# A change to a kernel

A Trainium2 kernel in raw Bass. Each change is traced through the code before it is run; then its result is given, and at the end why.

## The inputs

The reference program's inputs, by name, type and shape:

~~~text
dense_ctx: float32 [512, 16]
ids: int32 [512, 32]
tbl_0: float32 [125000, 32]
tbl_1: float32 [125000, 32]
tbl_2: float32 [1250, 32]
tbl_3: float32 [125000, 32]
tbl_4: float32 [1250, 32]
tbl_5: float32 [1250, 32]
tbl_6: float32 [1000, 32]
tbl_7: float32 [1250, 32]
tbl_8: float32 [1000, 32]
tbl_9: float32 [12500, 32]
tbl_10: float32 [1250, 32]
tbl_11: float32 [125000, 32]
tbl_12: float32 [1000, 32]
tbl_13: float32 [125000, 32]
tbl_14: float32 [125000, 32]
tbl_15: float32 [125000, 32]
tbl_16: float32 [1000, 32]
tbl_17: float32 [1000, 32]
tbl_18: float32 [12500, 32]
tbl_19: float32 [1000, 32]
tbl_20: float32 [1250, 32]
tbl_21: float32 [1000, 32]
tbl_22: float32 [1000, 32]
tbl_23: float32 [1000, 32]
tbl_24: float32 [1000, 32]
tbl_25: float32 [1000, 32]
tbl_26: float32 [1250, 32]
tbl_27: float32 [12500, 32]
tbl_28: float32 [1250, 32]
tbl_29: float32 [1000, 32]
tbl_30: float32 [1000, 32]
tbl_31: float32 [1250, 32]
W_top1: float32 [272, 512]
b_top1: float32 [512]
W_top2: float32 [512, 256]
b_top2: float32 [256]
W_top3: float32 [256, 1]
L0_rec_W0: float32 [1024, 128]
L0_rec_W1: float32 [4096, 128]
~~~

## The kernel

This version passes the check below. Lines that stand in the diff are not repeated here, as marked.

~~~python
from contextlib import ExitStack
import concourse.bass as bass
from concourse import mybir
FP32 = mybir.dt.float32
INT32 = mybir.dt.int32
ALU = mybir.AluOpType
ACT = mybir.ActivationFunctionType
P = 128
B, F, D = 512, 32, 32
J = 128
CTX = 16
N1, N2 = 512, 256
T = B // P
# ... lines 14 to 29 stand in the diff
    with ExitStack() as ctx:
        def sbuf(name, shape, dt=FP32):
            return ctx.enter_context(nc.sbuf_tensor(name, shape, dt))
        def sem(name):
# ... lines 34 to 61 stand in the diff
        top2 = sbuf("top2", [P, M1, N2])
        top3 = sbuf("top3", [P, M2])
        bias1 = sbuf("bias1", [P, M1])
# ... lines 65 to 84 stand in the diff
        blocks_cleared = sem("blocks_cleared")
        gathered = sem("gathered")
        rows_turned = sem("rows_turned")
        fields_ready = sem("fields_ready")
        blocks_ready = sem("blocks_ready")
        pairs_ready = sem("pairs_ready")
        squares_ready = sem("squares_ready")
        w0_turned = sem("w0_turned")
# ... lines 93 to 108 stand in the diff
        wide_packed = sem("wide_packed")
        x_summed = sem("x_summed")
        x_saved = sem("x_saved")
        h1_summed = sem("h1_summed")
        h1_ready = sem("h1_ready")
        h2_summed = sem("h2_summed")
        h2_ready = sem("h2_ready")
        y_summed = sem("y_summed")
# ... lines 117 to 136 stand in the diff
                    (top1[:, :, :], w_top1[0:2 * J, :].rearrange("(k p) n -> p k n", p=P)),
                    (top1_ctx[:, :], w_top1[2 * J:2 * J + CTX, :]),
                    (top2[:, :, :], w_top2.rearrange("(k p) n -> p k n", p=P)),
                    (top3[:, :], w_top3.rearrange("(k p) n -> p (k n)", p=P)),
                    (bias1[:, :], b_top1.rearrange("(k p) -> p k", p=P)),
                    (bias2[:, :], b_top2.rearrange("(k p) -> p k", p=P)),
                ):
                    sp.dma_start(dst, src).then_inc(tower_loaded, 16)
            with sp.Fori(0, T) as t:
                sp.wait_ge(quad_saved_act, t * NQ + NQ)
# ... lines 147 to 153 stand in the diff
            sp.wait_ge(y_stored, 16)
        @block.gpsimd
        def _(pool):
            nc.gpsimd.memset(ident[:, :], 0.0).then_inc(ident_cleared, 1)
            pool.wait_ge(ident_cleared, 1)
            nc.gpsimd.affine_select(out=ident[:, :], in_=ident[:, :], compare_op=ALU.not_equal, fill=1.0,
                                    base=0, pattern=[[-1, P]], channel_multiplier=1).then_inc(ident_ready, 1)
            pool.wait_ge(ids_loaded, 16)
            for t in range(T):
                if t:
                    pool.wait_ge(rows_turned, t)
                for f in range(F):
                    pool.indirect_dma_start(rows[:, f * D:(f + 1) * D], None, tables[f],
                                            bass.IndirectOffsetOnAxis(idx[:, t, f:f + 1], 0)
                                            ).then_inc(gathered, 16)
# ... lines 169 to 297 stand in the diff
                for i in range(m):
# ... lines 299 to 309 stand in the diff
            def save_x(t):
                act.wait_ge(x_summed, t + 1)
                nc.scalar.copy(inter[:, :, :], ps_x).then_inc(x_saved, 1)
            act.wait_ge(tower_loaded, 16 * 7)
            form_squares(0)
            for k in range(NQ):
                save_quad(0, k)
            with act.Fori(1, T) as t:
                form_squares(t)
# ... lines 319 to 327 stand in the diff
            def mm(*args, **kw):
# ... lines 329 to 378 stand in the diff
                    pe.wait_ge(squares_ready, 2 * (t + 1))
                if k % (NQ // 2) == 0:
                    pe.wait_ge(pairs_ready, 2 * t + 1 + k // (NQ // 2))
                if not first:
                    pe.wait_ge(quad_saved_act, t * NQ + k - 1)
                    pe.wait_ge(quad_saved_dve, t * NQ + k - 1)
# ... lines 385 to 410 stand in the diff
                        mm(ps_h1[:, m, :], top1[:, 0, cols], inter[:, 0, :], start=True, stop=False)
                        mm(ps_h1[:, m, :], top1[:, 1, cols], inter[:, 1, :], start=False, stop=False)
# ... lines 413 to 440 stand in the diff
    import concourse.bacc as bacc
    from concourse.bass_utils import run_bass_kernel_spmd
    nc = bacc.Bacc("TRN2", target_bir_lowering=False, num_devices=1)
    arrays = {}
    def dram(name):
        a = np.ascontiguousarray(inputs[name])
        arrays["in_" + name] = a
        return nc.dram_tensor("in_" + name, a.shape, mybir.dt.from_np(a.dtype), kind="ExternalInput").ap()
    tables = [dram(f"tbl_{f}") for f in range(F)]
    args = {name: dram(name) for name in ("dense_ctx", "ids", "W_top1", "b_top1", "W_top2", "b_top2", "W_top3",
                                          "L0_rec_W0", "L0_rec_W1")}
    out = nc.dram_tensor("out", (B, 1), FP32, kind="ExternalOutput").ap()
    build(nc, args["dense_ctx"], args["ids"], tables, args["W_top1"], args["b_top1"], args["W_top2"],
          args["b_top2"], args["W_top3"], args["L0_rec_W0"], args["L0_rec_W1"], out)
    result = run_bass_kernel_spmd(nc, [arrays], core_ids=[0])
    return result.results[0]["out"]
~~~

## The check

Each version is built for the chip and then run in the instruction-level simulator with its race detector on. The run must end, and the outputs must be finite and agree with the reference within bounds. A version can fail by a data race, a semaphore race, a deadlock, NaN or inf, wrong values, a read of memory that it has not written, or a refusal by the build. The simulator fills memory that was never written with NaN and refuses most reads of bytes that still belong to an earlier tile.

## Change 1, to the kernel above

~~~diff
--- before.py
+++ after.py
@@ -14,16 +14,18 @@
 Q = P // D
 G = P // Q
 HALF = F // 2
-S = HALF // 2
-PAIRS = HALF * (HALF - 1) // 2
-ROW = S * HALF
-WRAP = HALF + S
+F4 = F // 4
+NEXT = F4 // 2
+WRAP = F4 + NEXT
+NEAR = 4 * F4 * (F4 - 1) // 2
+SQ = F4 * F4
+FAR = 2 * SQ
+PAIRS = NEAR + FAR
 CROSS = HALF * HALF
-FW = CROSS + F
+LW = SQ + CROSS + F
 BANK = 512
 QUAD = BANK // P
 NQ = G // QUAD
-F8 = F // Q
 HPB = BANK // J
 M1, M2 = N1 // P, N2 // P
 def build(nc, dense_ctx, ids, tables, w_top1, b_top1, w_top2, b_top2, w_top3, w0, w1, out):
@@ -34,28 +36,33 @@
             return ctx.enter_context(nc.semaphore(name))
         idx = sbuf("idx", [P, T, F], INT32)
         rows = sbuf("rows", [P, F * D])
-        fields = sbuf("fields", [P, 2, WRAP, G])
+        fields = sbuf("fields", [P, 4, WRAP, G])
         diag_blocks = sbuf("diag_blocks", [P, G, Q, F])
-        pairs = sbuf("pairs", [P, G, 2, ROW])
+        pairs = sbuf("pairs", [P, G, PAIRS])
         squares = sbuf("squares", [P, G * 2 * F])
         squares_v = squares[:, :].rearrange("p (g k f) -> p g k f", g=G, k=2)
-        sums = sbuf("sums", [P, 2 * F * P + 2 * F8 * P + F * P])
-        at = 2 * F * P
-        tri = sums[:, 0:at].rearrange("p (c h x) -> p c h x", c=2, h=F)
-        packed = sums[:, at:at + 2 * F8 * P].rearrange("p (k f x) -> p k f x", k=2, f=F8)
-        at += 2 * F8 * P
+        sums = sbuf("sums", [P, (F + HALF + 2 * F4 + F) * P])
+        at = F * P
+        near = sums[0:NEAR, 0:at].rearrange("p (h x) -> p h x", h=F)
+        far = sums[:, at:at + HALF * P].rearrange("p (h x) -> p h x", h=HALF)
+        at += HALF * P
+        packed = sums[:, at:at + 2 * F4 * P].rearrange("p (k f x) -> p k f x", k=2, f=F4)
+        at += 2 * F4 * P
         wide = sums[0:2 * F, at:at + F * P].rearrange("p (h x) -> p h x", h=F)
-        moved = sums[:, at:at + F * P].rearrange("p (c h r) -> p c h r", c=2, h=HALF)
-        left = sums[:, 0:F * FW].rearrange("p (h w) -> p h w", h=F)
-        sq_cols = sums[:, F * FW:F * FW + F8 * P].rearrange("p (f r) -> p f r", f=F8)
         w1_sb = sbuf("w1_sb", [P, F, J])
-        w0_sb = sbuf("w0_sb", [P, F8, J])
+        w0_sb = sbuf("w0_sb", [P, F4, J])
         w0_t = squares[:, 0:F * F].rearrange("p (a c) -> p a c", a=F)
-        w0_wrap = squares[:, F * F:F * F + F * WRAP].rearrange("p (k a c) -> p k a c", k=2, a=HALF)
-        w_pair = sbuf("w_pair", [P, 2, ROW])
-        w_cross = sbuf("w_cross", [P, FW])
-        v_pair = sbuf("v_pair", [P, 2, F, J])
-        v_square = sbuf("v_square", [P, F8, J])
+        w0_wrap = squares[:, F * F:F * F + F * WRAP].rearrange("p (u a c) -> p u a c", u=4, a=F4)
+        w_near = sbuf("w_near", [P, NEAR])
+        w_rest = sbuf("w_rest", [P, FAR + CROSS + F])
+        v_near = sbuf("v_near", [P, F, J])
+        v_far = sbuf("v_far", [P, HALF, J])
+        v_square = sbuf("v_square", [P, F4, J])
+        moved_near = sbuf("moved_near", [P, F, NEAR])
+        late = sbuf("late", [P, F4 * P])
+        moved_far = [part.rearrange("p (h r) -> p h r", h=F4)
+                     for part in (sums[:, F * LW:F * LW + F4 * P], late[:, :])]
+        moved_square = squares[:, 0:F4 * P].rearrange("p (f r) -> p f r", f=F4)
         ident = sbuf("ident", [P, P])
         top1 = sbuf("top1", [P, 2, N1])
         top1_ctx = sbuf("top1_ctx", [CTX, N1])
@@ -65,20 +72,39 @@
         bias2 = sbuf("bias2", [P, M2])
         dense = sbuf("dense", [P, T, CTX])
         dense_t = sbuf("dense_t", [CTX, T, P])
-        inter = sbuf("inter", [P, 2, P])
-        hid1 = sbuf("hid1", [P, M1, P])
-        hid2 = sbuf("hid2", [P, M2, P])
+        inter = late[:, 0:2 * P].rearrange("p (k x) -> p k x", k=2)
+        hid1 = late[:, 2 * P:(2 + M1) * P].rearrange("p (m x) -> p m x", m=M1)
+        hid2 = late[:, (2 + M1) * P:(2 + M1 + M2) * P].rearrange("p (m x) -> p m x", m=M2)
         y_row = sbuf("y_row", [1, B])
         psum = ctx.enter_context(nc.psum_tensor("psum", [P, 8, BANK], FP32))
         quad_banks = [[psum[:, 2 * kind + n, :].rearrange("p (x h) -> p h x", h=F) for n in range(2)]
                       for kind in range(3)]
         ps_x = psum[:, 6, 0:2 * P].rearrange("p (k x) -> p k x", k=2)
-        ps_h2 = psum[:, 6, 2 * P:4 * P].rearrange("p (m x) -> p m x", m=M2)
         ps_h1 = psum[:, 7, :].rearrange("p (m x) -> p m x", m=M1)
-        ps_y = psum[0:1, 7, 0:P]
+        ps_h2 = psum[:, 7, 0:M2 * P].rearrange("p (m x) -> p m x", m=M2)
+        ps_y = psum[0:1, 7, M2 * P:(M2 + 1) * P]
+        def view(flat, start, *dims):
+            return bass.AP(flat.tensor, flat.offset + start, [flat.ap[0], *dims])
+        def left_at(h, a, c):
+            a, c = min(a, c), max(a, c)
+            second = h >= HALF
+            if a < HALF <= c:
+                at = SQ + a * HALF + c - HALF
+            elif c < HALF:
+                at = a * F4 + c - F4
+            else:
+                at = SQ + CROSS + F + (a - HALF) * F4 + c - HALF - F4
+            return h * LW + at - second * SQ
+        def squares_at(h):
+            return h * LW + SQ + CROSS - (h >= HALF) * SQ
+        def others(quarter):
+            half = quarter // 2
+            return ((4 * half + 1 - quarter) * F4, F4), ((1 - half) * HALF, HALF)
+        def near_row(s, quarter, i):
+            return (s - 1) * F + quarter * (F4 if s < NEXT else F4 // 2) + i
         ids_loaded = sem("ids_loaded")
         w0_loaded = sem("w0_loaded")
-        w1_loaded = sem("w1_loaded")
+        w1_loaded = [sem(f"w1_loaded{n}") for n in range(4)]
         tower_loaded = sem("tower_loaded")
         ident_cleared = sem("ident_cleared")
         ident_ready = sem("ident_ready")
@@ -93,16 +119,22 @@
         w0_t_saved = sem("w0_t_saved")
         dense_turned = sem("dense_turned")
         dense_saved = sem("dense_saved")
+        w_rest_ready = sem("w_rest_ready")
         w0_wrapped = sem("w0_wrapped")
-        w_cross_ready = sem("w_cross_ready")
-        w_pair_ready = sem("w_pair_ready")
+        w_near_ready = sem("w_near_ready")
+        near_cleared = sem("near_cleared")
         left_formed = sem("left_formed")
         left_saved = sem("left_saved")
-        moved_ready = sem("moved_ready")
+        moved_far_ready = sem("moved_far_ready")
+        moved_near_ready = sem("moved_near_ready")
         squares_copied = sem("squares_copied")
-        sq_cols_ready = sem("sq_cols_ready")
+        moved_square_ready = sem("moved_square_ready")
         v_formed = sem("v_formed")
         v_saved = sem("v_saved")
+        v_turned = sem("v_turned")
+        v_added = sem("v_added")
+        v_square_turned = sem("v_square_turned")
+        v_square_saved = sem("v_square_saved")
         quad_formed = sem("quad_formed")
         quad_saved_act = sem("quad_saved_act")
         quad_saved_dve = sem("quad_saved_dve")
@@ -117,20 +149,18 @@
         y_saved = sem("y_saved")
         y_stored = sem("y_stored")
         block = ctx.enter_context(nc.Block())
-        NV = 2 * F // HPB + 2
+        NF, NN = HALF // HPB, F // HPB
         PACKS = 16 * 2 * Q
-        def v_order(k):
-            n = HALF // HPB
-            step, k = divmod(k, 2 * n)
-            half, k = divmod(k, n)
-            return half, ((half + step) % 2) * HALF + k * HPB
+        w0_v = w0.rearrange("(r f c) j -> r c f j", r=Q, f=F4)
         @block.sync
         def _(sp):
             sp.dma_start(idx[:, :, :], ids.rearrange("(t p) f -> p t f", p=P)).then_inc(ids_loaded, 16)
-            w0_v = w0.rearrange("(r f c) j -> r c f j", r=Q, f=F8)
-            for r in range(Q):
+            for r in (0, 1):
                 sp.dma_start(w0_sb[r * F:(r + 1) * F, :, :], w0_v[r]).then_inc(w0_loaded, 16)
-            sp.dma_start(w1_sb[:, :, :], w1.rearrange("(h m) j -> m h j", m=J)).then_inc(w1_loaded, 16)
+            w1_v = w1.rearrange("(h m) j -> m h j", m=J)
+            for n in range(4):
+                part = slice(n * F4, (n + 1) * F4)
+                sp.dma_start(w1_sb[:, part, :], w1_v[:, part, :]).then_inc(w1_loaded[n], 16)
             with nc.allow_non_contiguous_dma(reason="a few hundred biases"):
                 for dst, src in (
                     (dense[:, :, :], dense_ctx.rearrange("(t p) c -> p t c", p=P)),
@@ -147,7 +177,7 @@
                 for kind in range(2):
                     for r in range(Q):
                         sp.dma_start(packed[r * F:(r + 1) * F, kind, :, :],
-                                     wide[kind * F:(kind + 1) * F, r * F8:(r + 1) * F8, :]
+                                     wide[kind * F:(kind + 1) * F, r * F4:(r + 1) * F4, :]
                                      ).then_inc(wide_packed, 16)
             sp.wait_ge(y_saved, T)
             sp.dma_start(out.rearrange("b o -> o b"), y_row[:, :]).then_inc(y_stored, 16)
@@ -169,129 +199,169 @@
         @block.vector
         def _(dve):
             nc.vector.memset(diag_blocks[:, :, :, :], 0.0).then_inc(blocks_cleared, 1)
+            nc.vector.memset(moved_near[:, :, :], 0.0).then_inc(near_cleared, 1)
             dve.wait_ge(w0_t_saved, 1)
             swapped = w0_t.rearrange("p a c -> p c a")
-            nc.vector.tensor_tensor(
-                w_cross[:, 0:CROSS].rearrange("p (a c) -> p a c", a=HALF),
-                w0_t[:, 0:HALF, HALF:F], swapped[:, 0:HALF, HALF:F], ALU.add)
-            nc.vector.tensor_copy(w_cross[:, CROSS:FW], squares[:, 0:F * F:F + 1]).then_inc(w_cross_ready, 1)
-            for half in range(2):
-                own = slice(half * HALF, (half + 1) * HALF)
-                first = slice(half * HALF, half * HALF + S)
-                nc.vector.tensor_tensor(w0_wrap[:, half, :, 0:HALF], w0_t[:, own, own], swapped[:, own, own],
-                                        ALU.add)
-                last = nc.vector.tensor_tensor(w0_wrap[:, half, :, HALF:WRAP], w0_t[:, own, first],
-                                               swapped[:, own, first], ALU.add)
+            for at, first, second in ((0, (0, F4), (F4, HALF)), (SQ, (0, HALF), (HALF, F)),
+                                      (SQ + CROSS + F, (HALF, HALF + F4), (HALF + F4, F))):
+                a, c = slice(*first), slice(*second)
+                n = (a.stop - a.start) * (c.stop - c.start)
+                nc.vector.tensor_tensor(w_rest[:, at:at + n].rearrange("p (a c) -> p a c", a=a.stop - a.start),
+                                        w0_t[:, a, c], swapped[:, a, c], ALU.add)
+            nc.vector.tensor_copy(w_rest[:, SQ + CROSS:SQ + CROSS + F], squares[:, 0:F * F:F + 1]
+                                  ).then_inc(w_rest_ready, 1)
+            quarter_step = (F4 * (F + 1), 4)
+            for at, n in ((0, F4), (F4, NEXT)):
+                last = nc.vector.tensor_tensor(
+                    w0_wrap[:, :, :, at:at + n], view(squares[:, :], 0, quarter_step, (F, F4), (1, n)),
+                    view(squares[:, :], 0, quarter_step, (1, F4), (F, n)), ALU.add)
             last.then_inc(w0_wrapped, 1)
             dve.wait_ge(w0_wrapped, 1)
+            for s in range(1, NEXT + 1):
+                n = F4 if s < NEXT else F4 // 2
+                start = near_row(s, 0, 0)
+                last = nc.vector.tensor_copy(
+                    w_near[:, start:start + 4 * n].rearrange("p (u i) -> p u i", u=4),
+                    view(squares[:, :], F * F + s, (F4 * WRAP, 4), (WRAP + 1, n)))
+            last.then_inc(w_near_ready, 1)
+            left = sums[:, 0:F * LW]
+            def left_view(h, a, c, steps):
+                here = left_at(h, a, c)
+                return view(left, here, *((left_at(h + x, a + y, c + z) - here, n) for (x, y, z), n in steps))
+            dve.wait_ge(near_cleared, 1)
             for half in range(2):
-                for s in range(1, S + 1):
-                    start = F * F + half * HALF * WRAP + s
-                    last = nc.vector.tensor_copy(w_pair[:, half, (s - 1) * HALF:s * HALF],
-                                                 squares[:, start:start + (HALF - 1) * (WRAP + 1) + 1:WRAP + 1])
-            last.then_inc(w_pair_ready, 1)
-            dve.wait_ge(left_saved, F // 2)
-            for half in range(2):
-                other, third = (HALF, 1) if half == 0 else (1, HALF)
-                base = half * HALF * FW
-                def products(i, k, n):
-                    start = base + i * FW + k * other
-                    step = FW + other
-                    v = sums[:, start:start + n * step].rearrange("p (i w) -> p w i", w=step)
-                    return v[:, 0:(HALF - 1) * third + 1:third, :]
-                for s in range(1, S + 1):
-                    for i, j, n in ((0, s, HALF - s), (HALF - s, 0, s)):
-                        last = nc.vector.tensor_tensor(
-                            moved[:, half, :, (s - 1) * HALF + i:(s - 1) * HALF + i + n],
-                            products(i, j, n), products(j, i, n), ALU.add)
-            last.then_inc(moved_ready, 1)
+                dve.wait_ge(left_saved, (half + 1) * F // 4)
+                i, j, c = half * HALF, half * HALF + F4, (1 - half) * HALF
+                for n in range(2):
+                    dst = moved_far[n][:, :, half * SQ:(half + 1) * SQ].rearrange("p h (i j) -> p h i j", i=F4)
+                    last = nc.vector.tensor_tensor(
+                        dst,
+                        left_view(i, j, c + n * F4, (((0, 0, 1), F4), ((1, 0, 0), F4), ((0, 1, 0), F4))),
+                        left_view(j, i, c + n * F4, (((0, 0, 1), F4), ((0, 1, 0), F4), ((1, 0, 0), F4))), ALU.add)
+                last.then_inc(moved_far_ready, 1)
+                for quarter in (2 * half, 2 * half + 1):
+                    for s in range(1, NEXT + 1):
+                        runs = ((0, s, F4 - s), (F4 - s, 0, s)) if s < NEXT else ((0, s, s),)
+                        for i, j, n in runs:
+                            row = near_row(s, quarter, i)
+                            i, j = i + quarter * F4, j + quarter * F4
+                            for c, nc_ in others(quarter):
+                                last = nc.vector.tensor_tensor(
+                                    moved_near[:, c:c + nc_, row:row + n],
+                                    left_view(i, j, c, (((0, 0, 1), nc_), ((1, 1, 0), n) if n > 1 else ((0, 0, 0), 1))),
+                                    left_view(j, i, c, (((0, 0, 1), nc_), ((1, 1, 0), n) if n > 1 else ((0, 0, 0), 1))),
+                                    ALU.add)
+                last.then_inc(moved_near_ready, 1)
             for r in range(Q):
-                last = nc.vector.tensor_copy(
-                    sq_cols[:, :, r * F:(r + 1) * F], left[:, r * F8:(r + 1) * F8, CROSS:FW])
+                last = nc.vector.tensor_copy(moved_square[:, :, r * F:(r + 1) * F],
+                                             view(left, squares_at(r * F4), (LW, F4), (1, F)))
             last.then_inc(squares_copied, 1)
             dve.wait_ge(squares_copied, 1)
             for r in range(Q):
-                half = 1 - r * F8 // HALF
-                other, third = (HALF, 1) if half == 0 else (1, HALF)
-                h0 = r * F8 % HALF
-                start = half * HALF * FW + h0 * third
-                v = sums[:, start:start + HALF * (FW + other)].rearrange("p (i w) -> p w i", w=FW + other)
-                cols = sq_cols[:, :, r * F + half * HALF:r * F + (half + 1) * HALF]
-                last = nc.vector.tensor_tensor(cols, cols, v[:, 0:(F8 - 1) * third + 1:third, :], ALU.add)
-            last.then_inc(sq_cols_ready, 1)
+                for i, n in others(r):
+                    cols = moved_square[:, :, r * F + i:r * F + i + n]
+                    last = nc.vector.tensor_tensor(
+                        cols, cols, left_view(i, i, r * F4, (((0, 0, 1), F4), ((1, 1, 0), n))), ALU.add)
+            last.then_inc(moved_square_ready, 1)
+            def add_moved(k):
+                dve.wait_ge(v_saved, k + 1)
+                dve.wait_ge(v_turned, k + 1)
+                if k < NF:
+                    v, turned = v_far[:, k * HPB:(k + 1) * HPB, :], psum[:, NF + k, :]
+                else:
+                    n = k - NF
+                    v, turned = v_near[0:NEAR, n * HPB:(n + 1) * HPB, :], psum[0:NEAR, 6 + n % 2, :]
+                v = v.rearrange("p h j -> p (h j)")
+                nc.vector.tensor_tensor(v, v, turned, ALU.add).then_inc(v_added, 1)
             def prepare(t):
                 dve.wait_ge(gathered, (t + 1) * (16 * F))
-                for half in range(2):
-                    last = nc.vector.transpose(
-                        fields[:, half, 0:HALF, :].rearrange("p f g -> p (f g)"),
-                        rows[:, half * HALF * D:(half + 1) * HALF * D])
+                for u in range(4):
+                    last = nc.vector.transpose(fields[:, u, 0:F4, :].rearrange("p f g -> p (f g)"),
+                                               rows[:, u * F4 * D:(u + 1) * F4 * D])
                 last.then_inc(rows_turned, 1)
                 dve.wait_ge(rows_turned, t + 1)
-                nc.vector.tensor_copy(fields[:, :, HALF:WRAP, :], fields[:, :, 0:S, :]).then_inc(fields_ready, 1)
-                for q in range(Q):
-                    own = slice(q * D, (q + 1) * D)
-                    last = nc.vector.tensor_copy(
-                        diag_blocks[own, :, q, :].rearrange("p g (k f) -> p g k f", k=2),
-                        fields[own, :, 0:HALF, :].rearrange("p k f g -> p g k f"))
-                last.then_inc(blocks_ready, 1)
+                nc.vector.tensor_copy(fields[:, :, F4:WRAP, :], fields[:, :, 0:NEXT, :]).then_inc(fields_ready, 1)
                 dve.wait_ge(fields_ready, t + 1)
                 for part in range(2):
                     gs = slice(part * G // 2, (part + 1) * G // 2)
+                    for q in range(Q):
+                        own = slice(q * D, (q + 1) * D)
+                        nc.vector.tensor_copy(
+                            diag_blocks[own, gs, q, :].rearrange("p g (u f) -> p g u f", u=4),
+                            fields[own, :, 0:F4, gs].rearrange("p u f g -> p g u f"))
+                    by_group = fields[:, :, :, gs].rearrange("p u f g -> p g u f")
+                    for s in range(1, NEXT + 1):
+                        n = F4 if s < NEXT else F4 // 2
+                        start = near_row(s, 0, 0)
+                        nc.vector.tensor_tensor(
+                            pairs[:, gs, start:start + 4 * n].rearrange("p g (u i) -> p g u i", u=4),
+                            by_group[:, :, :, 0:n], by_group[:, :, :, s:s + n], ALU.mult)
                     for half in range(2):
-                        flat = fields[:, half, :, :].rearrange("p f g -> p (f g)")
-                        for s in range(1, S + 1):
-                            last = nc.vector.tensor_tensor(
-                                pairs[:, gs, half, (s - 1) * HALF:s * HALF],
-                                fields[:, half, 0:HALF, gs].rearrange("p f g -> p g f"),
-                                fields[:, half, s:s + HALF, gs].rearrange("p f g -> p g f"), ALU.mult)
+                        start = NEAR + half * SQ
+                        shape = [P, G // 2, F4, F4]
+                        last = nc.vector.tensor_tensor(
+                            pairs[:, gs, start:start + SQ].rearrange("p g (i j) -> p g i j", i=F4),
+                            by_group[:, :, 2 * half, 0:F4].unsqueeze(3).to_broadcast(shape),
+                            by_group[:, :, 2 * half + 1, 0:F4].unsqueeze(2).to_broadcast(shape), ALU.mult)
                     last.then_inc(pairs_ready, 1)
+            def save_quad(t, k):
+                dve.wait_ge(quad_formed, t * NQ + k + 1)
+                for half in range(2):
+                    own = slice(half * SQ, (half + 1) * SQ)
+                    last = nc.vector.tensor_copy(
+                        far[own, :, k * QUAD * Q:(k + 1) * QUAD * Q],
+                        quad_banks[1][k % 2][own, (1 - half) * HALF:(2 - half) * HALF, :])
+                last.then_inc(quad_saved_dve, 1)
+            for k in range(NF):
+                add_moved(k)
             dve.wait_ge(blocks_cleared, 1)
             prepare(0)
-            def save_quads(t):
-                for k in range(NQ):
-                    dve.wait_ge(quad_formed, t * NQ + k + 1)
-                    nc.vector.tensor_copy(tri[0:PAIRS, 1, :, k * QUAD * Q:(k + 1) * QUAD * Q],
-                                          quad_banks[1][k % 2][0:PAIRS]).then_inc(quad_saved_dve, 1)
-            save_quads(0)
+            for n in range(2):
+                add_moved(NF + n)
+            for k in range(NQ):
+                save_quad(0, k)
+                if k < NN - 2:
+                    add_moved(NF + 2 + k)
             with dve.Fori(1, T) as t:
                 prepare(t)
                 dve.wait_ge(x_summed, t)
-                save_quads(t)
+                for k in range(NQ):
+                    save_quad(t, k)
         @block.scalar
         def _(act):
+            for r in (2, 3):
+                act.dma_start(w0_sb[r * F:(r + 1) * F, :, :], w0_v[r]).then_inc(w0_loaded, 16)
             act.wait_ge(w0_turned, 1)
-            nc.scalar.copy(w0_t.rearrange("p (r f) c -> p f r c", f=F8),
+            nc.scalar.copy(w0_t.rearrange("p (r f) c -> p f r c", f=F4),
                            psum[:, 0:2, :].rearrange("p b (f r c) -> p (b f) r c", f=HPB, r=Q)
                            ).then_inc(w0_t_saved, 1)
-            act.wait_ge(dense_turned, 1)
-            nc.scalar.copy(dense_t[:, :, :].rearrange("p t (g q) -> p t q g", q=Q),
-                           psum[0:CTX, 2, :].rearrange("p (t q g) -> p t q g", t=T, q=Q)
-                           ).then_inc(dense_saved, 1)
             for k in range(F // 2):
                 act.wait_ge(left_formed, k + 1)
                 b = 2 + 2 * (k % 3)
-                nc.scalar.copy(left[:, 2 * k:2 * k + 2, :], psum[:, b:b + 2, 0:FW]).then_inc(left_saved, 1)
-            for k in range(NV):
+                nc.scalar.copy(sums[:, 2 * k * LW:2 * (k + 1) * LW].rearrange("p (h w) -> p h w", h=2),
+                               psum[:, b:b + 2, 0:LW]).then_inc(left_saved, 1)
+            for k in range(NF + NN):
                 act.wait_ge(v_formed, k + 1)
-                source = psum[:, k % 8, :]
-                if k < NV - 2:
-                    half, h = v_order(k)
-                    nc.scalar.copy(v_pair[0:PAIRS, half, h:h + HPB, :].rearrange("p h j -> p (h j)"),
-                                   source[0:PAIRS]).then_inc(v_saved, 1)
-                else:
-                    n = k - (NV - 2)
-                    nc.scalar.copy(v_square[:, n * HPB:(n + 1) * HPB, :].rearrange("p h j -> p (h j)"),
-                                   source).then_inc(v_saved, 1)
+                v = v_far[:, k * HPB:(k + 1) * HPB, :] if k < NF else \
+                    v_near[0:NEAR, (k - NF) * HPB:(k - NF + 1) * HPB, :]
+                nc.scalar.copy(v.rearrange("p h j -> p (h j)"), psum[0:v.shape[0], k % 4, :]).then_inc(v_saved, 1)
+            act.wait_ge(v_square_turned, 1)
+            nc.scalar.copy(v_square[:, :, :].rearrange("p h j -> p (h j)"),
+                           psum[:, 4:6, :].rearrange("p b n -> p (b n)")).then_inc(v_square_saved, 1)
+            act.wait_ge(dense_turned, 1)
+            nc.scalar.copy(dense_t[:, :, :].rearrange("p t (g q) -> p t q g", q=Q),
+                           psum[0:CTX, 0, :].rearrange("p (t q g) -> p t q g", t=T, q=Q)
+                           ).then_inc(dense_saved, 1)
             def form_squares(t):
                 act.wait_ge(fields_ready, t + 1)
-                source = fields[:, :, 0:HALF, :].rearrange("p k f g -> p g k f")
+                source = fields[:, :, 0:F4, :].rearrange("p u f g -> p g u f")
                 for kind, fn in ((0, ACT.Square), (1, ACT.Copy)):
-                    nc.scalar.activation(squares_v[:, :, kind, :].rearrange("p g (k f) -> p g k f", k=2),
+                    nc.scalar.activation(squares_v[:, :, kind, :].rearrange("p g (u f) -> p g u f", u=4),
                                          source, fn).then_inc(squares_ready, 1)
             def save_quad(t, k):
                 act.wait_ge(quad_formed, t * NQ + k + 1)
                 columns = slice(k * QUAD * Q, (k + 1) * QUAD * Q)
-                nc.scalar.copy(tri[0:PAIRS, 0, :, columns], quad_banks[0][k % 2][0:PAIRS])
+                nc.scalar.copy(near[:, :, columns], quad_banks[0][k % 2][0:NEAR])
                 nc.scalar.copy(wide[:, :, columns], quad_banks[2][k % 2][0:2 * F]).then_inc(quad_saved_act, 1)
             def hidden(summed, dst, src, bias, done, t, m):
                 act.wait_ge(summed, t + 1)
@@ -299,11 +369,11 @@
                     last = nc.scalar.activation(dst[:, i, :], src[:, i, :], ACT.Relu, bias=bias[:, i:i + 1])
                 last.then_inc(done, 1)
             def tower_step(k, t):
+                if k == 0:
+                    hidden(h1_summed, hid1, ps_h1, bias1, h1_ready, t, M1)
                 if k == 1:
-                    hidden(h1_summed, hid1, ps_h1, bias1, h1_ready, t, M1)
-                if k == 3:
                     hidden(h2_summed, hid2, ps_h2, bias2, h2_ready, t, M2)
-                if k == 5:
+                if k == 2:
                     act.wait_ge(y_summed, t + 1)
                     nc.scalar.copy(y_row[:, bass.ds(t * P, P)].rearrange("p (q g) -> p g q", q=Q),
                                    ps_y.rearrange("p (g q) -> p g q", q=Q)).then_inc(y_saved, 1)
@@ -319,9 +389,12 @@
                 save_x(t - 1)
                 for k in range(NQ):
                     save_quad(t, k)
-                    tower_step(k, t - 1)
+                    if k == 5:
+                        tower_step(0, t - 1)
+                tower_step(1, t - 1)
+                tower_step(2, t - 1)
             save_x(T - 1)
-            for k in range(NQ):
+            for k in range(3):
                 tower_step(k, T - 1)
         @block.tensor
         def _(pe):
@@ -329,50 +402,60 @@
                 return nc.tensor.matmul(*args, **kw)
             pe.wait_ge(ident_ready, 1)
             pe.wait_ge(w0_loaded, 16 * Q)
-            for f in range(F8):
+            for f in range(F4):
                 last = nc.tensor.transpose(psum[:, f // HPB, f % HPB * P:(f % HPB + 1) * P],
                                            w0_sb[:, f, :], ident[:, :])
             last.then_inc(w0_turned, 1)
-            pe.wait_ge(tower_loaded, 16 * 7)
-            for t in range(T):
-                last = nc.tensor.transpose(psum[0:CTX, 2, t * P:(t + 1) * P], dense[:, t, :], ident[:, :])
-            last.then_inc(dense_turned, 1)
-            pe.wait_ge(w1_loaded, 16)
-            pe.wait_ge(w_cross_ready, 1)
-            pe.wait_ge(dense_saved, 1)
+            pe.wait_ge(w_rest_ready, 1)
             for k in range(F // 2):
+                if 2 * k % F4 == 0:
+                    pe.wait_ge(w1_loaded[2 * k // F4], 16)
                 if k >= 3:
                     pe.wait_ge(left_saved, k - 2)
+                start = 0 if 2 * k < HALF else SQ
                 for n in range(2):
-                    last = mm(psum[:, 2 + 2 * (k % 3) + n, 0:FW], w1_sb[:, 2 * k + n, :], w_cross[:, :],
-                              start=True, stop=True)
+                    last = mm(psum[:, 2 + 2 * (k % 3) + n, 0:LW], w1_sb[:, 2 * k + n, :],
+                              w_rest[:, start:start + LW], start=True, stop=True)
                 last.then_inc(left_formed, 1)
-            pe.wait_ge(w_pair_ready, 1)
-            pe.wait_ge(w0_t_saved, 1)
-            for k in range(NV - 2):
-                half, h = v_order(k)
-                own = h // HALF == half
-                if k == 0:
-                    pe.wait_ge(left_saved, F // 2)
-                if not own:
-                    pe.wait_ge(moved_ready, 1)
-                if k >= 8:
-                    pe.wait_ge(v_saved, k - 7)
-                last = mm(psum[0:PAIRS, k % 8, :], w_pair[:, half, 0:PAIRS], w1_sb[:, h:h + HPB, :],
-                          start=True, stop=own)
-                if not own:
-                    for n in range(HPB):
-                        last = mm(psum[0:PAIRS, k % 8, n * J:(n + 1) * J],
-                                  moved[:, half, h % HALF + n, 0:PAIRS], ident[:, :],
-                                  start=False, stop=n == HPB - 1)
+            pe.wait_ge(left_saved, F // 2)
+            for k in range(NF):
+                for half in range(2):
+                    at, h = half * (SQ + CROSS + F), (1 - half) * HALF + k * HPB
+                    last = mm(psum[half * SQ:(half + 1) * SQ, k, :], w_rest[:, at:at + SQ],
+                              w1_sb[:, h:h + HPB, :], start=True, stop=True)
                 last.then_inc(v_formed, 1)
-            pe.wait_ge(sq_cols_ready, 1)
-            for k in range(NV - 2, NV):
-                pe.wait_ge(v_saved, k - 7)
+            pe.wait_ge(moved_far_ready, 2)
+            for h in range(HALF):
+                last = nc.tensor.transpose(psum[:, NF + h // HPB, h % HPB * J:(h % HPB + 1) * J],
+                                           moved_far[h // F4][:, h % F4, :], ident[:, :])
+                if h % HPB == HPB - 1:
+                    last.then_inc(v_turned, 1)
+            pe.wait_ge(w_near_ready, 1)
+            for k in range(NN):
+                pe.wait_ge(v_saved, NF + k - 3)
+                mm(psum[0:NEAR, k % 4, :], w_near[:, :], w1_sb[:, k * HPB:(k + 1) * HPB, :],
+                   start=True, stop=True).then_inc(v_formed, 1)
+            pe.wait_ge(v_added, NF)
+            pe.wait_ge(moved_square_ready, 1)
+            for f in range(F4):
+                last = nc.tensor.transpose(psum[:, 4 + f // HPB, f % HPB * J:(f % HPB + 1) * J],
+                                           moved_square[:, f, :], ident[:, :])
+            last.then_inc(v_square_turned, 1)
+            def turn_near(k):
+                if k >= 2:
+                    pe.wait_ge(v_added, NF + k - 1)
                 for n in range(HPB):
-                    last = nc.tensor.transpose(psum[:, k % 8, n * J:(n + 1) * J],
-                                               sq_cols[:, (k - NV + 2) * HPB + n, :], ident[:, :])
-                last.then_inc(v_formed, 1)
+                    last = nc.tensor.transpose(psum[0:NEAR, 6 + k % 2, n * J:(n + 1) * J],
+                                               moved_near[:, k * HPB + n, :], ident[:, :])
+                last.then_inc(v_turned, 1)
+            pe.wait_ge(moved_near_ready, 2)
+            for k in range(2):
+                turn_near(k)
+            pe.wait_ge(tower_loaded, 16 * 7)
+            pe.wait_ge(v_saved, NF + NN)
+            for t in range(T):
+                last = nc.tensor.transpose(psum[0:CTX, 0, t * P:(t + 1) * P], dense[:, t, :], ident[:, :])
+            last.then_inc(dense_turned, 1)
             def form_quad(t, k, first=False):
                 if k == 0:
                     pe.wait_ge(blocks_ready, t + 1)
@@ -385,26 +468,28 @@
                 for n in range(QUAD):
                     g = k * QUAD + n
                     blocks = diag_blocks[:, g, :, :].rearrange("p q h -> p (q h)")
-                    for kind, lhs in enumerate((pairs[:, g, 0, 0:PAIRS], pairs[:, g, 1, 0:PAIRS],
+                    for kind, lhs in enumerate((pairs[:, g, 0:NEAR], pairs[:, g, NEAR:PAIRS],
                                                 squares[:, g * 2 * F:(g + 1) * 2 * F])):
                         last = mm(psum[0:lhs.shape[1], 2 * kind + k % 2, n * P:(n + 1) * P], lhs, blocks,
                                   start=True, stop=True)
                 last.then_inc(quad_formed, 1)
-            def contract(t):
+            def contract(t, behind=None):
                 pe.wait_ge(quad_saved_act, (t + 1) * NQ)
                 pe.wait_ge(quad_saved_dve, (t + 1) * NQ)
-                for half in range(2):
-                    for h in range(F):
-                        mm(ps_x[:, 1, :], v_pair[0:PAIRS, half, h, :], tri[0:PAIRS, half, h, :],
-                           start=half == 0 and h == 0, stop=False)
+                for h in range(F):
+                    mm(ps_x[:, 1, :], v_near[0:NEAR, h, :], near[:, h, :], start=h == 0, stop=False)
+                if behind is not None:
+                    behind()
+                for h in range(HALF):
+                    mm(ps_x[:, 1, :], v_far[:, h, :], far[:, h, :], start=False, stop=False)
                 pe.wait_ge(wide_packed, (t + 1) * PACKS)
-                for f in range(F8):
-                    mm(ps_x[:, 1, :], v_square[:, f, :], packed[:, 0, f, :], start=False, stop=f == F8 - 1)
-                for f in range(F8):
-                    last = mm(ps_x[:, 0, :], w0_sb[:, f, :], packed[:, 1, f, :], start=f == 0, stop=f == F8 - 1)
+                for f in range(F4):
+                    mm(ps_x[:, 1, :], v_square[:, f, :], packed[:, 0, f, :], start=False, stop=f == F4 - 1)
+                for f in range(F4):
+                    last = mm(ps_x[:, 0, :], w0_sb[:, f, :], packed[:, 1, f, :], start=f == 0, stop=f == F4 - 1)
                 last.then_inc(x_summed, 1)
             def tower_step(k, t):
-                if k == 1:
+                if k == 0:
                     pe.wait_ge(x_saved, t + 1)
                     for m in range(M1):
                         cols = slice(m * P, (m + 1) * P)
@@ -413,28 +498,35 @@
                         last = mm(ps_h1[:, m, :], top1_ctx[:, cols], dense_t[:, bass.ds(t, 1), :],
                                   start=False, stop=True)
                     last.then_inc(h1_summed, 1)
-                if k == 3:
+                if k == 1:
                     pe.wait_ge(h1_ready, t + 1)
                     for m in range(M2):
                         for i in range(M1):
                             last = mm(ps_h2[:, m, :], top2[:, i, m * P:(m + 1) * P], hid1[:, i, :],
                                       start=i == 0, stop=i == M1 - 1)
                     last.then_inc(h2_summed, 1)
-                if k == 5:
+                if k == 2:
                     pe.wait_ge(h2_ready, t + 1)
                     for i in range(M2):
                         last = mm(ps_y, top3[:, i:i + 1], hid2[:, i, :], start=i == 0, stop=i == M2 - 1)
                     last.then_inc(y_summed, 1)
-            pe.wait_ge(v_saved, NV)
             for k in range(NQ):
+                if k == 0:
+                    pe.wait_ge(v_square_saved, 1)
+                    pe.wait_ge(dense_saved, 1)
                 form_quad(0, k, first=k < 2)
+                if k < NN - 2:
+                    turn_near(2 + k)
+            pe.wait_ge(v_added, NF + NN)
             contract(0)
             with pe.Fori(1, T) as t:
                 for k in range(NQ):
                     form_quad(t, k)
-                    tower_step(k, t - 1)
-                contract(t)
-            for k in range(NQ):
+                    if k == 4:
+                        tower_step(0, t - 1)
+                tower_step(1, t - 1)
+                contract(t, lambda: tower_step(2, t - 1))
+            for k in range(3):
                 tower_step(k, T - 1)
 def kernel(**inputs):
     import numpy as np
~~~

### Trace

1. The diff, hunk by hunk.
- Constants: F4=8, NEXT=4, WRAP=12, NEAR=112, SQ=64, FAR=128, PAIRS=240, CROSS=256, LW=352, with Q=4, G=32, QUAD=4, NQ=8, HPB=4.
- Buffers: `fields` [P,4,12,32], `pairs` [P,32,240], `sums` recut into `near`, `far`, `packed`, `wide`; new `w_near`, `w_rest`, `v_near`, `v_far`, `moved_near`, `late`; `moved_far`, `moved_square` are aliases.
- `inter`, `hid1`, `hid2` move into `late`; `ps_h2` and `ps_y` sit in bank 7; index helpers; `w1_loaded` becomes four semaphores.
- Semaphores added or renamed: `w_rest_ready`, `w_near_ready`, `near_cleared`, `moved_*_ready`, `v_turned`, `v_added`, `v_square_turned`, `v_square_saved`.
- Sync engine: two of the `w0` loads, `w1` in four parts; F8 renamed to F4.
- VectorE: new weight set-up, `add_moved`, `prepare` rewritten, `save_quad` per k.
- ScalarE: two `w0` loads, saves reordered, tower steps renumbered 0 to 2.
- TensorE: set-up rewritten, `turn_near`, `contract` with `behind`, new loop order. The head of `form_quad` stands unchanged as context.

2. Removed blocks and the semaphore traffic that goes with them. In the old `prepare` the four copies into `diag_blocks` were followed by `last.then_inc(blocks_ready, 1)`. That line is removed. The new copies into `diag_blocks[own, gs, q, :]` lie inside `for part in range(2)` and carry no `then_inc`. The increments left in `prepare` are `rows_turned`, `fields_ready` and `pairs_ready`.

3. Does the wait on `blocks_ready` go too? The TensorE hunk ends with the context lines `def form_quad(t, k, first=False):`, `if k == 0:`, `pe.wait_ge(blocks_ready, t + 1)`, without a minus sign. The printed kernel continues with `pe.wait_ge(squares_ready, 2 * (t + 1))`. The semaphore is still declared by `blocks_ready = sem("blocks_ready")`. So `form_quad(0, 0, first=True)` waits for `blocks_ready >= 1`.

4. Does any other line raise `blocks_ready`? The VectorE program is printed whole, from the first memset to the `Fori` loop, and its new text names `blocks_cleared` but never `blocks_ready`. The GpSimd program raises `ident_cleared`, `ident_ready`, `gathered`. The printed sync lines raise the load semaphores, `wide_packed` and `y_stored`. The printed ScalarE and TensorE lines hold no increment of it. In the passing version T calls of `prepare` gave the values 1 to 4, exactly what `t + 1` asks for, so the removed line was the whole supply. After the change the value stays 0 and TensorE stops at that wait on every schedule.

5. What follows from the stop. `quad_formed` is raised only at the end of `form_quad`. VectorE reaches `save_quad(0, 0)` and waits for `quad_formed >= 1`. ScalarE does the same in its `save_quad(0, 0)`. The sync engine waits for `quad_saved_act >= 8`. GpSimd gets `rows_turned >= 1`, gathers tile 1, then waits for `rows_turned >= 2`, which needs `prepare(1)` behind the blocked saves. No engine reaches its end. The remaining question is whether something fails before this point.

6. Does the set-up reach `form_quad`? `w0_loaded` gets 2×16 from sync and 2×16 from ScalarE, meeting `16 * Q` = 64 only in full. `left_formed` and `left_saved` run to 16; VectorE waits for 8 and 16. `v_formed` gives 4+8 = 12 and ScalarE consumes 12. For near k=0 TensorE waits `v_saved >= 1` before reusing bank 0; for k=7, `>= 8`, the save of near k=3 from bank 3. `v_added >= 4` comes from `add_moved(0..3)`, which need `v_saved` and `v_turned` up to 4, both given earlier. The set-up chain closes.

7. Space per partition, in KiB: `idx` 0.5, `rows` 4, `fields` 6, `diag_blocks` 16, `pairs` 30, `squares` 8, `sums` 48, `w1_sb` 16, `w0_sb` 4, `w_near` 0.44, `w_rest` 1.63, `v_near` 16, `v_far` 8, `v_square` 4, `moved_near` 14, `late` 4, `ident` 0.5, `top1` 4, `top1_ctx` 2, `top2` 4, `dense` 0.25, `dense_t` 2, `y_row` 2, biases under 0.1. The sum is about 195.4. The Trainium skill, "SBUF — State Buffer", gives about 208 KiB usable, so 12 KiB remain.

8. Bounds of the new views. `left` is `sums[:, 0:11264]`; `moved_far[0]` is columns 11264 to 12288, the exact end of `sums` (96×128). `w_rest` has 416 columns; `start + LW` = 64+352 = 416, and the last block is 352 to 416. `left_at(31, 23, 31)` = 31×352 + 352+56+7 − 64 = 11263, the last column of `left`. The `w_near` view for s=3 ends at 1024+3+288+91 = 1406, under 1024+384. `near_row(4, 3, 0)` = 96+12 = 108, with n=4 ending at 112. All lie inside.

9. Reads before writes. For half 0, VectorE has `left_saved >= 8`, rows h=0..15, and reads h up to 15; half 1 reads h 16..31 after 16. `moved_near` leaves the own-quarter columns unwritten, but the memset covers them and `dve.wait_ge(near_cleared, 1)` precedes the adds. `moved_far` gets columns 0:64 and 64:128 for both n, and TensorE waits `moved_far_ready >= 2`. Nothing unwritten is read.

10. Aliases in `squares`. `moved_square` overwrites `w0_t`, last read by VectorE before `dve.wait_ge(w0_wrapped, 1)`, an earlier wait on the same engine. `form_squares(0)` overwrites `moved_square`, which TensorE transposes; ScalarE has passed `act.wait_ge(v_square_turned, 1)` by then. The `w_near` copies read `w0_wrap`, and `fields_ready` comes from a later VectorE instruction after several waits. These accesses are ordered.

11. PSUM banks in set-up. The far matmuls write banks 0 to 3 after `left_saved >= 16`; the second half starts at partition 64 with 64 columns, a legal tile start. Transposes fill banks 4 to 7 while ScalarE reads 0 to 3. The square transposes reuse banks 4, 5 after `v_added >= 4`, which also frees 6, 7 for `turn_near(0)` and `turn_near(1)`. The dense transposes take bank 0 after `v_saved >= 12`. `add_moved` has one PSUM input and both operands start at partition 0. No bank is shared by two engines unguarded.

12. Operand shapes. The widest access patterns, such as `by_group[:, :, :, 0:n]` and the broadcasts to [P,16,8,8], have three free dimensions, as the old `diag_blocks` copy had; matmul outputs are at most 512 columns. No refusal shows in the printed lines.

13. Past the stop, briefly. `pairs_ready` is raised after the `diag_blocks` copies of each part, so it was evidently meant to replace `blocks_ready`, but the wait was left in. The new bank 7 layout and `late` aliases are never reached.

14. Weighing. The set-up is ordered, fits and reads only written bytes. The one certain fault is `pe.wait_ge(blocks_ready, t + 1)` at t=0, k=0 with no increment left, met on every schedule before any quad is formed. A refusal of one of the hand-built views or a race report in set-up is possible but not shown. The run is expected to hang at that wait.

Verdict before the run: it deadlocks (chance of passing: 2 in 100).

### Result

The version deadlocked.

~~~text
DeadlockException: Deadlock detected!
simulate(): machine quiescent with 19 timeline(s) still parked — deadlock:
  core 0 I-1061: parked on SemWait { wait: SyncWait { sync_type: semaphore, id: 113, ant_name: Some("blocks_ready"), wait_mode: sem_ge_imm, wait_value: Some(1), wait_reg: None }, receive_overhead_ns: 12 }
  core 0 I-292: parked on SemWait { wait: SyncWait { sync_type: semaphore, id: 111, ant_name: Some("rows_turned"), wait_mode: sem_ge_imm, wait_value: Some(2), wait_reg: None }, receive_overhead_ns: 8 }
  core 0 I-624: parked on SemWait { wait: SyncWait { sync_type: semaphore, id: 136, ant_name: Some("quad_formed"), wait_mode: sem_ge_imm, wait_value: Some(1), wait_reg: None }, receive_overhead_ns: 7 }
  core 0 I-76: parked on SemWait { wait: SyncWait { sync_type: semaphore, id: 137, ant_name: Some("quad_saved_act"), wait_mode: sem_ge_reg, wait_value: None, wait_reg: Some("SP_tmp_73") }, receive_overhead_ns: 0 }
  core 0 I-818: parked on SemWait { wait: SyncWait { sync_type: semaphore, id: 136, ant_name: Some("quad_formed"), wait_mode: sem_ge_imm, wait_value: Some(1), wait_reg: None }, receive_overhead_ns: 8 }
[cut]
~~~

## Trying a fix

Steps 2 to 5 of the trace found this: the first parked wait asks `blocks_ready` for 1, and the deleted increment was its only supply. The `pairs_ready` wait already covers each half's `diag_blocks` copies, so the stale wait should go. The message is cut after five waits.

~~~diff
--- before.py
+++ after.py
@@ -459,5 +459,4 @@
             def form_quad(t, k, first=False):
                 if k == 0:
-                    pe.wait_ge(blocks_ready, t + 1)
                     pe.wait_ge(squares_ready, 2 * (t + 1))
                 if k % (NQ // 2) == 0:
~~~

`pairs_ready` rises after the copies into the same `gs` of `diag_blocks`, on the same in-order engine, and TensorE waits for it at k=0 and k=4, so no operand loses its guard. The saves, `turn_near` and `add_moved` counts close, and so do the tower steps. The quads, the bank 7 layout, the `late` aliases and the numeric result run for the first time; a hidden wrong value or race there is the main risk. Chance of passing: 87 in 100.

The patched version passed the check.

The pass confirms that `pairs_ready` carries the order the deleted wait was meant to give, and that the quads, tower steps and bank 7 layout run clean; the patched version was not run on a chip. It cures the fault and gives up nothing. The declaration `blocks_ready = sem("blocks_ready")` stays, unused in the printed lines. The forecast's "the `late` aliases" is too wide: `moved_far[1]` already ran in set-up; only `inter`, `hid1` and `hid2` had not.

## Why change 1 failed

The rule comes from the code: a wait needs an increment that can reach its value. Before the change, `last.then_inc(blocks_ready, 1)` after the `diag_blocks` copies gave one increment for each `prepare`, and that protected the first read of the blocks. After it, the increment of `pairs_ready` in each `part` does, as it follows the copies on the in-order VectorE queue.

A chip would hang too: the Trainium skill, "Debugging Trainium Hangs", lists unsatisfiable semaphore waits as a cause of hangs.

The trace in hindsight. Steps 2 to 4 decided it, and step 5's chain of parked waits matches the message.

Step 13 is false in "`late` aliases are never reached": `moved_far[1]` is made from `late[:, :]`, written by VectorE and transposed by TensorE in set-up; only `inter`, `hid1` and `hid2` go unreached.

The parked wait for 1 bears out step 4: nothing raised `blocks_ready` before the stop. The first result also settles step 14's doubts: the build accepted the views, and set-up ran up to `form_quad` in the simulator. The patched version then passed, so the check found no second fault behind the stop.

To carry over. When a rewrite moves or merges the instructions that carried a `then_inc`, list each semaphore whose increment was removed and look for its `wait_ge` in the code that stays, on every engine; a wait that is reached and whose count the increments left cannot supply hangs on every schedule.
